# A change to a kernel

A Trainium2 kernel in raw Bass. Each change is traced through the code before it is run; then its result is given, and at the end why.

## The inputs

From the reference program:

~~~python
kernel_name = 'mk_xattn_seq_d1_seqx_r2_9f31bb'
~~~

The reference program's inputs, by name, type and shape:

~~~text
x: float32 [16, 512, 512]
ctx_1024: float32 [16, 512, 512]
L0_xattn_wq: float32 [512, 512]
L0_xattn_wk: float32 [512, 512]
L0_xattn_wv: float32 [512, 512]
L0_xattn_bq: float32 [512]
L0_xattn_bk: float32 [512]
L0_xattn_bv: float32 [512]
L0_xattn_wo: float32 [512, 512]
L0_xattn_bo: float32 [512]
L0_xattn_ln1_g: float32 [512]
L0_xattn_ln1_b: float32 [512]
L0_xattn_ln2_g: float32 [512]
L0_xattn_ln2_b: float32 [512]
L0_xattn_w1: float32 [512, 2048]
L0_xattn_b1: float32 [2048]
L0_xattn_w2: float32 [2048, 512]
L0_xattn_b2: float32 [512]
~~~

## The kernel

This version passes the check below. Parts that the changes do not touch are left out, as marked.

~~~python
from contextlib import ExitStack
import concourse.bass as bass
from concourse import mybir
from concourse.alu_op_type import AluOpType as ALU
ACT = mybir.ActivationFunctionType
F32 = mybir.dt.float32
F32R = mybir.dt.float32r
BF16 = mybir.dt.bfloat16
P = 128
EPS = 1e-5
MASKED = 3.0e38
HEADS = 16
BANKS_S = 2
BANKS_D = 3
SLOTS_S = 4
LAG = 3
POS = [0, 1, 3, 2]
def tile_of(k):
    if k < 4:
        return 0, k, (0, 1)
    return 1, (k - 4) // 2, (2 + (k - 4) % 2,)
ACT_MOVES = [(5, 9, 11), (5, 9, 11), (3, 5, 7, 9, 11), (5, 9, 11)]
def act_moves(n):
    g, k = divmod(n, 12)
    return k in ACT_MOVES[g % 4]
ATTENTION_AT = {
    "wq_hi": 0, "wq_lo": 8192, "xnT_hi": 16384, "xnT_lo": 24576, "wk_hi": 32768, "wk_lo": 40960, "cT_hi": 49152,
    "cT_lo": 57344, "wv_hi": 65536, "wv_lo": 73728, "c_raw": 81920, "st_hi": 86016, "st_lo": 90112, "stack": 94208,
    "pT": 126976, "sm": 147456, "v_sb": 155648, "oT_hi": 163840, "oT_lo": 172032, "wo_hi": 180224, "wo_lo": 188416,
    "xt": 196608, "rT": 204800, "bo_row": 206848, "mask": 208896, "vec": 209920, "bqs": 210048, "mins": 210080,
    "sums": 210208, "recips": 210336, "stats": 210464, "mv": 210560, "ve": 210592, "rstd": 210624, "wq_scale": 210656,
    "ident": 210944, "nhalf": 211456}
FEED_AT = {
    "w1_hi": 0, "w1_lo": 28672, "g": 57344, "xn": 73728, "hT": 81920, "b_hi": 90112, "b_lo": 104448, "a_hi": 118784,
    "s_sums": 126976, "spare": 131072, "xr": 135168, "b2_row": 143360, "w2_hi": 145408, "w2_lo": 174080, "a_lo": 202752,
    "vecb": 211520, "statsb": 211648, "mvb": 211744, "veb": 211776, "rstdb": 211808}
def stage_a(nc, x, ctxT, wq, wk, wv, wo, vecs, bo, x1, feed_args):
    B, S, D = x.shape
    HD = D // HEADS
    KT = D // P
    QT = S // P
    NG = HEADS // 4
    TG = 12
# ... lines 44 to 67 stand in the diff
                done = 0
                for k, n in at.items():
                    steps[TG * g + k].append((job, done, done + n))
                    done += n
                assert done == COUNT[job[0]]
        return steps
    assert B > 2
    with ExitStack() as ctx:
        base = -(-nc.sbuf_base // 64) * 64
        def sb(name, shape, dt=F32):
            return nc.alloc_sbuf_tensor_at(name, shape, dt, offset=base + ATTENTION_AT[name])
        def pb(name):
            return ctx.enter_context(nc.psum_tensor(name, [P, 512], F32))
        def sem(name):
            return ctx.enter_context(nc.semaphore(name))
# ... lines 83 to 85 left out
        bqs = sb("bqs", [P, NG])
        wq_scale = sb("wq_scale", [P, KT])
        bo_row = sb("bo_row", [P, D])
        xt = sb("xt", [P, QT, D])
# ... lines 90 to 98 left out
        sm = sb("sm", [P, SLOTS_S, 512])
        pT = sb("pT", [P, 4, 1280])
        rT = sb("rT", [P, 512])
        oT_hi = sb("oT_hi", [P, NG, S], F32R)
        oT_lo = sb("oT_lo", [P, NG, S], F32R)
        mask = sb("mask", [P, 512], BF16)
        ident = sb("ident", [P, P])
        mins = sb("mins", [P, 2, 16])
        sums = sb("sums", [P, 2, 16])
        recips = sb("recips", [P, 2, 16])
# ... lines 109 to 114 left out
        raw = [pT_flat[:, 0:KT * D], pT_flat[:, KT * D:2 * KT * D], sm[:].rearrange("p t n -> p (t n)"),
               pT_flat[:, 0:KT * D]]
        assert SLOTS_S * 512 == KT * D
        bvx = rT[:].rearrange("p (t m) -> p t m", t=KT)
        bank_s = [pb(f"bank_s{i}") for i in range(BANKS_S)]
        bank_t = [pb(f"bank_t{i}") for i in range(2)]
        bank_v = pb("bank_v")
        bank_d = [pb(f"bank_d{i}") for i in range(BANKS_D)]
        vec_in, bo_in = sem("vec_in"), sem("bo_in")
        raw_in = [sem(f"raw_in{i}") for i in range(4)]
        x_in = [sem(f"x_in{t}") for t in range(4)]
        res_in, stored = sem("res_in"), sem("stored")
        c_in = [sem(f"c_in{i}") for i in range(2)]
        stacked = sem("stacked")
        carriers = sem("carriers")
        ready = sem("ready")
        consts, bias_mm, scaled, w_hi_done, w_lo_done, wo_lo_done, bvx_ok, bias_ok = (
            sem(n) for n in ("consts", "bias_mm", "scaled", "w_hi_done", "w_lo_done", "wo_lo_done", "bvx_ok", "bias_ok"))
# ... lines 133 to 140 stand in the diff
        bn_ok, mv_ok, ve_ok, rstd_ok, xn_ok, c_hi_ok, c_done, res_ok = (
            sem(n) for n in ("bn_ok", "mv_ok", "ve_ok", "rstd_ok", "xn_ok", "c_hi_ok", "c_done", "res_ok"))
        def jobs_of(steps):
            order, finished, ends = [], [], {}
            for n, slot in enumerate(steps):
                for job, first, last in slot:
                    if first == 0:
                        order.append((job, n // TG))
                    if last == COUNT[job[0]]:
                        finished.append((job, n // TG))
                    ends[job, n // TG] = n
            return order, finished, ends
        class Iteration:
            def __init__(self, b, start, steps, per_batch=0, first=False, last=False, tail=False):
                self.b, self.start, self.steps, self.per_batch = b, start, steps, per_batch
                self.first, self.last, self.tail = first, last, tail
                self.order, self.finished, self.ends = jobs_of(steps)
            def place(self, job, g):
                if g < 0:
                    return {"V0a": -1}[job]
                return self.order.index((job, g))
            def bank(self, job, g):
                return (self.start + self.place(job, g)) % BANKS_D
            def done(self, job, g):
                return self.b * self.per_batch + (self.start + self.finished.index((job, g)) + 1)
            def bank_wait(self, job, g):
                return self.b * (self.per_batch // BANKS_D) + ((self.start + self.place(job, g)) // BANKS_D + 1)
            def bank_read(self, job, g):
                return self.b * (self.per_batch // BANKS_D) + ((self.start + self.place(job, g)) // BANKS_D + 2)
# ... lines 170 to 173 left out
        pro = Iteration(0, 0, [[(job, 0, COUNT[job[0]])] for job in PRO], first=True)
# ... lines 175 to 178 left out
        def over_batches(eng, body):
            body(Iteration(0, len(PRO), first_plan, first=True))
            with eng.Fori(1, B - 1) as b:
# ... lines 182 to 187 left out
        last_it = Iteration(B - 1, mid_start + (B - 2) * PER, last_plan, last=True)
        tail_it = Iteration(B, last_it.start + count(last_plan), beside([TAIL], False, False), tail=True)
        banks = [bank_v, bank_d[tail_it.bank("O3", 0)], bank_d[tail_it.bank("O1", 0)], bank_d[tail_it.bank("O2", 0)],
                 bank_s[0], bank_s[1], bank_t[0], bank_t[1]]
        def bank_taken(t):
            return d_free[tail_it.bank(f"O{t}", 0)], tail_it.bank_read(f"O{t}", 0)
        feed_sync, feed_tensor, feed_vector, feed_scalar, feed_gpsimd = stage_b(
            nc, base, sem, banks, ident, nhalf, bank_taken, (stored, 64 * B + 16), x1, *feed_args)
        block = ctx.enter_context(nc.Block())
        @block.sync
        def _(sp):
# ... lines 199 to 202 left out
            def load_c(m, fb):
                sp.dma_start(c_raw[:, fb % 2, :], one(c_v, m)[:, fb, :]).then_inc(c_in[fb % 2], 16)
            def stack_parts(it, w, job, g, par, G):
                def copy(part, src):
                    sp.dma_start(stack[32 * part:32 * part + 32, par, w, :, :].bitcast(F32),
                                 src[:, w, :].bitcast(F32)).then_inc(stacked, 16)
                sp.wait_ge(qk_hi, G * 2 + (w + 1))
                for part in ((0, 1), (0, 2))[w]:
                    copy(part, st_hi)
                sp.wait_ge(d_free[it.bank(job, g)], it.bank_read(job, g))
                copy(2 - w, st_lo)
            sp.sem_inc(stored, 16)
            sp.dma_start(vec[:], vecs).then_inc(vec_in, 16)
            def load_x(m, t):
                sp.dma_start(xt[:, t, :], one(x_v, m)[:, t, :]).then_inc(x_in[t], 16)
# ... lines 218 to 227 left out
            sp.dma_start(bo_row[:], bo.partition_broadcast(P)).then_inc(bo_in, 16)
# ... lines 229 to 235 left out
            for w, job in enumerate(("Q0", "K0")):
                stack_parts(pro, w, job, 0, 0, 0)
            def stacks(it, g):
                if g > 0:
                    sp.wait_ge(scored, it.b * TB + TG * g)
                    sp.sem_inc(carriers, 1)
                elif not it.first:
                    sp.wait_ge(scored, it.b * TB)
                    sp.sem_inc(carriers, 1)
                for w, name in enumerate("QK"):
                    stack_parts(it, w, f"{name}{(g + 1) % NG}", g, (g + 1) % 2, it.b * NG + (g + 1))
            def store(it, t):
                g = 0 if it.tail or t == 0 else 1
                sp.wait_ge(d_free[it.bank(f"O{t}", g)], it.bank_read(f"O{t}", g))
                sp.dma_start(one(x1_v, it.b - 1)[:, t, :], xt[:, t, :]).then_inc(stored, 16)
            def body(it):
                b = it.b
                if it.tail:
                    sp.wait_ge(pv_done, B * (2 * NG) + 2)
# ... lines 255 to 258 left out
                if not it.last:
# ... lines 260 to 262 left out
                for g in range(2):
                    stacks(it, g)
                    if it.first and g == 0:
                        sp.wait_ge(dense, pro.done("X3", 0))
                    for t in ((0,), (1, 2, 3))[g]:
# ... lines 268 to 270 left out
                        if not it.last:
                            load_x(b + 1, t)
                stacks(it, 2)
                if not it.last:
# ... lines 275 to 278 left out
                    sp.wait_ge(dense, it.done("X3", 2))
                sp.dma_start(xt[:], one(x_v, b)).then_inc(res_in, 16)
                if not it.last:
                    stacks(it, 3)
                else:
                    sp.wait_ge(dense, it.done("V1b", 2))
                    feed_first()
            over_batches(sp, body)
            sp.wait_ge(stored, 64 * B + 16)
            feed_main()
        @block.tensor
        def _(pe):
            feed_begin, feed_transposes, feed_main = feed_tensor(pe)
            def split_product(out, lh, ll, rh, rl, first, last):
                pe.matmul(out, lh, rh, start=first, stop=False)
                pe.matmul(out, lh, rl, start=False, stop=False)
                return pe.matmul(out, ll, rh, start=False, stop=last)
            def dense_step(it, job, g, i, j):
                kind, bank = job[0], bank_d[it.bank(job, g)]
                if i == 0:
                    pe.wait_ge(d_free[it.bank(job, g)], it.bank_wait(job, g))
                if kind == "X":
                    t, m = int(job[1]), (0 if it is pro else it.b + 1)
                    pe.wait_ge(xn_ok, m * QT + (t + 1))
                    for f in range(KT):
                        mm = pe.transpose(bank[:, P * f:P * f + P], xt[:, t, P * f:P * f + P], ident[:])
                elif kind == "B":
                    pe.wait_ge(bvx_ok, 1)
                    pe.wait_ge(raw_in[3], 16)
# ... lines 308 to 318 stand in the diff
                        pe.wait_ge(wo_lo_done, 1)
                    if i == 0 and job == "O0":
                        pe.wait_ge(oT_done, it.b * NG + 1)
                    if i == 0 and job == "Q0":
                        for m in range(QT - BANKS_D, QT):
                            x, xg = f"X{m}", 0 if it is pro else 2
                            pe.wait_ge(d_free[it.bank(x, xg)], it.bank_read(x, xg))
                    for n in range(i, j):
                        tile, at = divmod(n, 12)
                        kt, part = divmod(at, 3)
                        if job == "K0" and part == 0:
                            pe.wait_ge(c_done, (0 if it is pro else it.b * 4 + 4) + (kt + 1))
                        if kind == "V":
                            kt, tile = n // 6, n // 3 % 2
                        cols, out = slice(P * t, P * t + P), bank[:]
                        if kind == "Q":
                            left, right, rows = w_of[0], xnT, slice(0, S)
                        elif kind == "K":
                            left, right, rows = w_of[1], cT, slice(0, S)
                        elif kind == "V":
                            left, right = cT, w_of[2]
                            cols = slice(P * (2 * t + tile), P * (2 * t + tile) + P)
                            rows = slice(HALF * "ab".index(job[2]), HALF * "ab".index(job[2]) + HALF)
                            out = bank[:, HALF * tile:HALF * tile + HALF]
                        else:
                            left, right, rows = oT, w_of[3], slice(0, D)
                            cols = slice(P * POS[t], P * POS[t] + P)
                        if kind == "V":
                            mm = pe.matmul(out, left[part // 2][:, kt, cols], right[part % 2][:, kt, rows],
                                           start=(n == 0), stop=(n >= 18), skip_group_check=True)
                            if job == "V1b" and n % 6 == 5 and n < 23:
                                mm.then_inc(c_used, 1)
                        else:
                            mm = pe.matmul(out, left[part // 2][:, kt, cols], right[part % 2][:, kt, rows],
                                           start=(at == 0), stop=(at == 11))
                if j == COUNT[kind]:
                    mm.then_inc(dense, 1)
            def score(it, n):
                g, k = divmod(n, TG)
                _, r, qts = tile_of(k)
                if k == 0:
                    pe.wait_ge(stacked, it.b * (96 * NG) + 96 * (g + 1))
                pe.wait_ge(masked, it.b * TB + (n + 1))
                off = 0
                for qt in qts:
                    w = P * (qt + 1)
                    mm = pe.matmul(bank_s[n % BANKS_S][:, off:off + w], stack[0:96, g % 2, 0, r, P * qt:P * qt + P],
                                   stack[0:96, g % 2, 1, r, 0:w], start=True, stop=True)
                    off += w
                mm.then_inc(scored, 1)
# ... lines 369 to 375 stand in the diff
                mm.then_inc(transposed, 1)
            def pv(it, g, pair):
                last_tile = TG * g + (3 if pair == 0 else 11)
# ... lines 379 to 385 stand in the diff
                    pe.wait_ge(d_free[it.bank(name, at)], it.bank_read(name, at))
                if pair == 0:
                    parts = [(0, 0, 256, 0), (1, 256, 128, 128)]
                else:
                    parts = [(0, 384, 256, 256), (1, 640, 256, 256), (2, 896, 256, 256), (3, 1152, 128, 256)]
                for j, at, w, to in parts:
                    for r in range(4):
                        h = 4 * (g % NG) + r
                        mm = pe.matmul(bank_v[32 * r:32 * r + 32, to:to + w], v_sb[:, j, HD * h:HD * h + HD],
                                       pT[:, r, at:at + w], start=(j == 0), stop=(j == len(parts) - 1),
                                       skip_group_check=True)
                mm.then_inc(pv_done, 1)
# ... lines 398 to 400 left out
            pe.sem_inc(transposed, SLOTS_S)
            pe.sem_inc(pv_done, 2)
            pe.wait_ge(vec_in, 16)
            pe.wait_ge(raw_in[0], 16)
            for g in range(NG):
                for kt in range(KT):
                    mm = pe.matmul(bank_s[0][:, g:g + 1], raw[0][:, D * kt + P * g:D * kt + P * g + P],
                                   vec[:, 1, kt:kt + 1], start=(kt == 0), stop=(kt == KT - 1))
            mm.then_inc(bias_mm, 1)
            pe.wait_ge(consts, 1)
            for job in PRO:
                if job == "Q0":
                    pe.wait_ge(w_lo_done, KT)
                if job == "K0":
                    pe.wait_ge(w_lo_done, KT + 1)
                if job == "V0a":
                    pe.wait_ge(w_lo_done, KT + 2)
                dense_step(pro, job, 0, 0, COUNT[job[0]])
            def body(it):
                for n, steps in enumerate(it.steps):
                    g, k = divmod(n, TG)
                    if it.tail and k == FEED_X_AT:
                        pe.wait_ge(masked, B * TB + BANKS_S)
                        for i in range(2):
                            pe.wait_ge(moved[i], B * (TB // 2) + 1)
                        feed_transposes()
                    if not it.tail:
                        score(it, n)
                    for job, i, j in steps:
                        dense_step(it, job, g, i, j)
                    if k == PV1_AT and not (it.first and g == 0):
                        pv(it, g - 1, 1)
                    if k == PV0_AT and not it.tail:
                        pv(it, g, 0)
# ... lines 435 to 441 stand in the diff
            pair, r, qts = tile_of(k)
            eng.wait_ge(transposed, it.b * TB + (n + 1 + SLOTS_S))
            eng.wait_ge(pv_done, it.b * (2 * NG) + (2 * g + pair + 1))
            bank = bank_t[n % 2]
            if pair == 0:
                out, src = pT[:, r, 0:384], bank[:, 0:384]
            else:
                qt = qts[0]
                first = 0 if qt == 3 else P
                out = pT[:, r, 384:1280].rearrange("p (c q) -> p c q", q=P)[:, first // P::2, :]
                src = bank[:, 0:P * (qt + 1)].rearrange("p (c q) -> p c q", q=P)
            copy(out, src).then_inc(moved[n % 2], 1)
        @block.vector
        def _(dve):
# ... lines 456 to 458 left out
            def layer_norm_stats(m, t):
                dve.wait_ge(x_in[t], m * 16 + 16)
                V.bn_stats(stats[:, t, :], xt[:, t, :]).then_inc(bn_ok, 1)
                if t < QT - 1:
                    return
                for t in range(QT):
                    dve.wait_ge(bn_ok, m * QT + (t + 1))
                    dve.sem_inc(carriers, 1)
                    V.bn_aggr(mv[:, t, :], stats[:, t, :]).then_inc(mv_ok, 1)
                dve.wait_ge(mv_ok, m * QT + QT)
                V.tensor_scalar(ve[:], mv[:, :, 1], EPS, None, ALU.add).then_inc(ve_ok, 1)
            def normalise(m, t):
                if t == 0:
                    dve.wait_ge(rstd_ok, m + 1)
                V.tensor_scalar(xt[:, t, :], xt[:, t, :], mv[:, t, 0:1], rstd[:, t:t + 1],
                                ALU.subtract, ALU.mult).then_inc(xn_ok, 1)
            def x_low(it, job, g, m):
                t = int(job[1])
                dve.wait_ge(x_hi, m * QT + (t + 1))
                cols = slice(P * t, P * t + P)
                V.tensor_tensor(xnT_lo[:, :, cols], bank_d[it.bank(job, g)][:].rearrange("p (f c) -> p f c", f=KT),
                                xnT_hi[:, :, cols].bitcast(F32), ALU.subtract).then_inc(d_free[it.bank(job, g)], 1)
            def qk_low(it, job, g, G):
# ... lines 482 to 484 left out
                V.scalar_tensor_tensor(st_lo[:, w, :], bank_d[bank][:], bias, st_hi[:, w, :].bitcast(F32),
                                       ALU.add, ALU.subtract).then_inc(d_free[bank], 1)
            def mask_and_max(it, n):
                g, k = divmod(n, TG)
                _, r, qts = tile_of(k)
                dve.wait_ge(scored, it.b * TB + (n + 1))
                dve.wait_ge(transposed, it.b * TB + (n + 1))
                dve.sem_inc(carriers, 1)
                off = 0
                for qt in qts:
                    w = P * (qt + 1)
                    c = 4 * POS[qt] + r
                    op = V.tensor_tensor_reduce(sm[:, n % SLOTS_S, off:off + w], bank_s[n % BANKS_S][:, off:off + w],
                                                mask[:, 512 - w:512], 1.0, 0.0, ALU.add, ALU.min,
# ... lines 499 to 510 stand in the diff
                dve.sem_inc(d_free[i], 1)
            dve.wait_ge(vec_in, 16)
            V.tensor_copy(bvx, vec[:, 4, :].unsqueeze(2).to_broadcast([P, KT, P])).then_inc(bvx_ok, 1)
            V.tensor_scalar(wq_scale[:], vec[:, 0, :], -SCALE, None, ALU.mult).then_inc(scaled, 1)
            def wq_low(kt):
                dve.wait_ge(w_hi_done, kt + 1)
                V.scalar_tensor_tensor(w_lo[0][:, kt, :], raw[0][:, D * kt:D * kt + D], wq_scale[:, kt:kt + 1],
                                       w_hi[0][:, kt, :].bitcast(F32), ALU.mult, ALU.subtract).then_inc(w_lo_done, 1)
            for t in range(QT):
                layer_norm_stats(0, t)
# ... lines 521 to 526 left out
            def weight_low(i, done):
                dve.wait_ge(w_hi_done, KT + i)
                V.tensor_tensor(w_lo[i][:].rearrange("p t n -> p (t n)"), raw[i],
                                w_hi[i][:].rearrange("p t n -> p (t n)").bitcast(F32),
                                ALU.subtract).then_inc(done, 1)
            for t in range(QT):
                x_low(pro, f"X{t}", 0, 0)
            dve.wait_ge(bias_mm, 1)
            V.tensor_tensor(bqs[:], bank_s[0][:, 0:NG], vec[:, 2, :], ALU.add).then_inc(bias_ok, 1)
            dve.wait_ge(bias_ok, 1)
            V.tensor_scalar(bqs[:], bqs[:], -SCALE, None, ALU.mult).then_inc(scaled, 1)
            weight_low(1, w_lo_done)
            dve.wait_ge(scaled, 2)
            qk_low(pro, "Q0", 0, 0)
            weight_low(2, w_lo_done)
            qk_low(pro, "K0", 0, 0)
            dve.wait_ge(dense, pro.done("B", 0))
            dve.wait_ge(bo_in, 16)
            V.tensor_tensor(bo_row[:], bank_d[pro.bank("B", 0)][:], bo_row[:],
                            ALU.add).then_inc(d_free[pro.bank("B", 0)], 1)
            weight_low(3, wo_lo_done)
            dve.wait_ge(consts, 2)
            def body(it):
                for n in range(len(it.steps) + it.tail):
                    g, k = divmod(n, TG)
                    if (n > LAG and not it.tail or n <= LAG and not it.first) and not act_moves(n - LAG - 1):
# ... lines 553 to 567 stand in the diff
                        for t in range(QT):
                            feed_normalise(0, t)
                        feed_w1(0, 0, 0)
                    if it.tail and n == 6:
                        feed_w1(0, 0, 1)
                    if it.tail and n == 7:
                        feed_w1(0, 0, 2)
                        feed_w1(0, 0, 3)
                    if it.tail and n == 8:
                        feed_h_low(0, "B11")
                        feed_h_sum(0, "T1")
                        feed_h_sum(0, "T3")
                    if it.tail and n == 9:
# ... lines 581 to 584 left out
                    if it.tail and n == 10:
# ... lines 586 to 588 left out
                    if it.tail and n == 11:
                        feed_w1(1, 1, 1)
                        feed_w1(1, 1, 2)
                    if not it.last and not it.tail:
# ... lines 593 to 598 left out
                    for job, jg in it.ended(n - 1):
                        if job[0] in "QK":
                            qk_low(it, job, jg, it.b * NG + (jg + 1))
                    for job, jg in it.ended(n):
                        if job[0] == "O":
                            t, bank = int(job[1]), it.bank(job, jg)
                            dve.wait_ge(dense, it.done(job, jg))
                            dve.wait_ge(res_ok, it.b * QT + (t + 1 - QT))
                            V.tensor_tensor(xt[:, t, :], bank_d[bank][:], xt[:, t, :],
                                            ALU.add).then_inc(d_free[bank], 1)
# ... lines 609 to 612 left out
        def _(act):
            A = nc.scalar
            feed_begin, feed_x_high, feed_w1_high, feed_h_high, feed_main = feed_scalar(act)
            feed_begin()
            def x_high(it, job, g):
                t = int(job[1])
                act.wait_ge(dense, it.done(job, g))
                A.copy(xnT_hi[:, :, P * t:P * t + P],
                       bank_d[it.bank(job, g)][:].rearrange("p (f c) -> p f c", f=KT)).then_inc(x_hi, 1)
            def qk_high(it, job, g, G):
                w, hg, bank = "QK".index(job[0]), int(job[1]), it.bank(job, g)
                act.wait_ge(dense, it.done(job, g))
                if it is not pro:
                    act.wait_ge(stacked, G * 96)
                bias = bqs[:, hg:hg + 1] if w == 0 else vec[:, 3, hg:hg + 1]
                A.activation(st_hi[:, w, :], bank_d[bank][:], ACT.Identity, bias=bias,
                             scale=1.0).then_inc(qk_hi, 1)
            def v_copy(it, job, g):
                t, half, bank = int(job[1]), "ab".index(job[2]), it.bank(job, g)
                act.wait_ge(dense, it.done(job, g))
                ahead = 1 if g == NG - 1 else 0
                if not (it.first and not ahead):
                    act.wait_ge(pv_done, it.b * (2 * NG) + (2 * NG * (ahead - 1) + 4 * half + 6))
                A.copy(v_sb[:, 2 * t:2 * t + 2, HALF * half:HALF * half + HALF],
                       bank_d[bank][:].rearrange("p (t c) -> p t c", t=2)).then_inc(d_free[bank], 1)
            def exponential(it, n):
                g, k = divmod(n, TG)
                _, r, qts = tile_of(k)
                act.wait_ge(masked, it.b * TB + (n + 1 + BANKS_S))
                off = 0
                for qt in qts:
                    w = P * (qt + 1)
                    c = 4 * POS[qt] + r
                    row = sm[:, n % SLOTS_S, off:off + w]
                    op = A.activation(row, row, ACT.Exp, bias=mins[:, g % 2, c:c + 1], scale=-1.0,
# ... lines 648 to 659 stand in the diff
            def weight_high(i):
                act.wait_ge(raw_in[i], 16)
                A.copy(w_hi[i][:].rearrange("p t n -> p (t n)"), raw[i]).then_inc(w_hi_done, 1)
            act.wait_ge(scaled, 1)
            act.wait_ge(raw_in[0], 16)
            for kt in range(KT):
                A.activation(w_hi[0][:, kt, :], raw[0][:, D * kt:D * kt + D], ACT.Identity, bias=0.0,
                             scale=wq_scale[:, kt:kt + 1]).then_inc(w_hi_done, 1)
            weight_high(1)
            for t in range(QT):
                x_high(pro, f"X{t}", 0)
            weight_high(2)
            act.wait_ge(scaled, 2)
            qk_high(pro, "Q0", 0, 0)
            qk_high(pro, "K0", 0, 0)
            weight_high(3)
            v_copy(pro, "V0a", 0)
            def body(it):
                for n in range(len(it.steps)):
                    g, k = divmod(n, TG)
                    x_ended = any(job[0] == "X" for job, _ in it.ended(n))
                    if (n > LAG and not it.tail or n <= LAG and not it.first) and act_moves(n - LAG - 1):
                        move_tile(act, A.copy, it, n - LAG - 1)
                    for job, jg in it.ended(n):
                        if job[0] == "V" and x_ended:
                            v_copy(it, job, jg)
                    for job, jg in it.ended(n):
                        if job[0] == "X":
                            x_high(it, job, jg)
# ... lines 689 to 696 stand in the diff
                        if job[0] in "QK":
                            qk_high(it, job, jg, it.b * NG + (jg + 1))
                        if job[0] == "V" and not x_ended:
                            v_copy(it, job, jg)
                    if it.tail and n == 1:
                        feed_w1_high(0, 0, ["A11"])
                    if it.tail and n == 3:
                        feed_w1_high(0, 0, ["A22"])
                    if it.tail and n == 4:
                        feed_w1_high(0, 0, ["A12"])
                    if it.tail and n == 5:
                        feed_w1_high(0, 0, ["S1", "S3"])
                    if it.tail and n == 7:
# ... lines 710 to 715 left out
                    if it.tail and n == 8:
                        for name in ("B11", "B21", "B22"):
                            feed_h_high(name)
                    if it.tail and n == 9:
                        for name in ("T1", "T3", "T2"):
                            feed_h_high(name)
                    if it.tail and n == 10:
                        feed_h_high("T4")
                        feed_w1_high(1, 1, ["A11", "A22", "A12"])
                    if it.tail and n == 11:
                        feed_w1_high(1, 1, ["S1", "S3", "S2", "S4"])
            over_batches(act, body)
            act.wait_ge(dense, tail_it.done("O3", 0))
            feed_main()
        @block.gpsimd
        def _(pool):
            G_ = nc.gpsimd
            feed_inverse_root, feed_main = feed_gpsimd(pool)
            def context(m, fb):
                pool.wait_ge(c_in[fb % 2], m * 32 + 16 * (fb // 2 + 1))
                pool.sem_inc(carriers, 1)
                G_.tensor_copy(cT_hi[:, fb, :], c_raw[:, fb % 2, :]).then_inc(c_hi_ok, 1)
                pool.wait_ge(c_hi_ok, m * 4 + (fb + 1))
                G_.tensor_tensor(out=cT_lo[:, fb, :], in0=c_raw[:, fb % 2, :], in1=cT_hi[:, fb, :].bitcast(F32),
                                 op=ALU.subtract).then_inc(c_done, 1)
# ... lines 741 to 761 stand in the diff
            G_.memset(nhalf[:], -0.5).then_inc(ready, 1)
            pool.wait_ge(ready, 3)
            G_.affine_select(out=ident[:], in_=ident[:], compare_op=ALU.is_equal, fill=0.0, base=0,
                             pattern=[[-1, P]], channel_multiplier=1).then_inc(consts, 1)
            G_.affine_select(out=mask[:, 384:512], in_=mask[:, 384:512], compare_op=ALU.is_ge, fill=MASKED, base=0,
                             pattern=[[-1, P]], channel_multiplier=1).then_inc(consts, 1)
            inverse_root(0)
# ... lines 769 to 802 stand in the diff
    B, S, D = x1.shape
    F = w1.shape[1]
    KT = D // P
    QT = S // P
    C = S // 2
    assert D == S and F == 4 * D and KT == 4
    STEPS = [(0, 0), (0, 1), (0, 2), (0, 3), (0, 4), (0, 5), (1, 0), (0, 6),
             (1, 1), (1, 2), (1, 3), (1, 4), (1, 5), (1, 6)]
    X_AFTER = {8: 0, 9: 1, 10: 2, 11: 3}
    COPIES = [(0, "P1"), (0, "P5"), (0, "U2"), (1, "P1"), (1, "P5"), (1, "U2")]
    ADDS = [(0, "C11"), (0, "C12"), (0, "C22"), (1, "C11"), (1, "C12"), (1, "C22")]
# ... lines 814 to 836 left out
    sums = sb("s_sums", [P, 4, C])
# ... lines 838 to 852 left out
    carriers = sem("carriersb")
    vec_in, b2_in = sem("vecb_in"), sem("b2_in")
    raw_in = [sem(f"rawb_in{i}") for i in range(4)]
    xn_in, xr_in, b_in, b_stored, stored = (sem(n) for n in ("xn_in", "xr_in", "b_in", "b_stored", "out_stored"))
    w_hi_ok, w_sum_ok, w_lo_ok = (sem(n) for n in ("w_hi_ok", "w_sum_ok", "w_lo_ok"))
    bn_ok, mv_ok, ve_ok, rstd_ok, xn_ok = (sem(n) for n in ("bnb_ok", "mvb_ok", "veb_ok", "rstdb_ok", "xnb_ok"))
    x_t, hT_ok = sem("x_t"), sem("hT_ok")
    b_hi_ok, b_sum_ok, b_lo_ok = (sem(n) for n in ("b_hi_ok", "b_sum_ok", "b_lo_ok"))
    step1, copied, added, gelu = (sem(n) for n in ("step1", "copied", "added", "gelu"))
    a_hi_ok, a_sum_ok, a_lo_ok = (sem(n) for n in ("a_hi_ok", "a_sum_ok", "a_lo_ok"))
    step2, summed, xr_ok = (sem(n) for n in ("step2", "summed", "xr_ok"))
# ... lines 864 to 873 left out
    sums_rows = sums[:].rearrange("p a c -> p (a c)").rearrange("p (t n) -> p t n", t=2)
# ... lines 875 to 901 left out
    def sync(sp):
# ... lines 903 to 916 left out
        def begin():
            sp.sem_inc(stored, 32)
# ... lines 919 to 933 left out
        def body(c, ph, first, last, ahead=False):
# ... lines 935 to 955 left out
            if ph == 1 and not last or ph == 0 and last:
                sp.wait_ge(step1, at(c, STEPS, (1, 6)))
                sp.wait_ge(b_stored, 32 * B)
# ... lines 959 to 969 left out
        def main():
# ... lines 971 to 979 left out
            sp.wait_ge(stored, 64 * B + 32)
        return begin, first_loads, second_loads, main
    def tensor(pe):
        def x_transpose(m, f, bank):
            if f == 0:
                pe.wait_ge(xn_ok, m * QT + QT)
            for t in range(QT):
                mm = pe.transpose(bank[:, P * t:P * t + P], xn[:, t, P * f:P * f + P], ident[:])
            mm.then_inc(x_t, 1)
# ... lines 989 to 994 left out
        def layer1(c, ph, first, d, at_place):
# ... lines 996 to 999 left out
            if d == 0 and ph == 1 and at_place == 0:
                pe.wait_ge(b_in, (c - B) * 32 + 32)
# ... lines 1002 to 1021 left out
            for m in range(2):
                cols = slice(P * (2 * d + m), P * (2 * d + m) + P)
                for kt in range(2):
                    mm = block_product(bank[:, C * m:C * m + C], w1_hi[:, at_place, kt, cols],
                                       w1_lo[:, at_place, kt, cols], b_hi[:, at_place, kt, :],
                                       b_lo[:, at_place, kt, :], at_place < 3 and m == 0 and kt == 0)
            mm.then_inc(step1, 1)
        def layer2(c, ph, first, k):
# ... lines 1030 to 1047 left out
            for h in range(2):
# ... lines 1049 to 1051 left out
                for kt in (2 * h, 2 * h + 1):
                    for t in range(2):
                        rows = slice(P * t, P * t + P)
                        mm = block_product(bank[:, C * t:C * t + C], a_hi[:, k % 2, kt, rows],
                                           a_lo[:, k % 2, kt, rows], w2_hi[:, k, kt, :], w2_lo[:, k, kt, :],
                                           k in (0, 1, 3) and kt == 0 and t == 0)
                mm.then_inc(step2, 1)
        def begin():
            pe.sem_inc(step1, len(STEPS))
            pe.sem_inc(step2, len(HALVES))
# ... lines 1062 to 1085 left out
    def vector(dve):
        V = nc.vector
        def layer_norm_stats(m, t):
# ... lines 1089 to 1093 left out
            for t in range(QT):
                dve.wait_ge(bn_ok, m * QT + (t + 1))
                dve.sem_inc(carriers, 1)
                V.bn_aggr(mv[:, t, :], stats[:, t, :]).then_inc(mv_ok, 1)
            dve.wait_ge(mv_ok, m * QT + QT)
            V.tensor_scalar(ve[:], mv[:, :, 1], EPS, None, ALU.add).then_inc(ve_ok, 1)
        def normalise(m, t):
            if t == 0:
                dve.wait_ge(rstd_ok, m + 1)
            V.tensor_scalar(xn[:, t, :], xn[:, t, :], mv[:, t, 0:1], rstd[:, t:t + 1],
                            ALU.subtract, ALU.mult).then_inc(xn_ok, 1)
        def low(out_, value, high, sem_):
            V.tensor_tensor(out_, value, high.bitcast(F32), ALU.subtract).then_inc(sem_, 1)
        def w1_parts(u, part, stage):
# ... lines 1108 to 1113 left out
            if stage == 0:
                operand_low("A11")
                operand_low("A22")
                V.tensor_tensor(q["A22"], q["A21"], q["A22"], ALU.add).then_inc(w_sum_ok, 1)
# ... lines 1118 to 1168 left out
        def add(c, d, name):
            place, bank, copy = {"C11": (2, bank_z, "P1"), "C12": (4, bank_y, "U2"), "C22": (5, bank_x[d], "P5")}[name]
            dve.wait_ge(copied, at(c, COPIES, (d, copy)))
            dve.wait_ge(step1, at(c, STEPS, (d, place)))
            V.tensor_tensor(g_block(d, name), bank[:].rearrange("p (m s) -> p m s", m=2), g_block(d, name),
                            ALU.add).then_inc(added, 1)
        def a_sum(c, name, h):
            s = sums[:, 2 * h:2 * h + 2, :]
            if name == "S1":
                dve.wait_ge(gelu, at(c, GELUS, (h, "C22")))
                V.tensor_tensor(s, g_block(h, "C12"), g_block(h, "C22"), ALU.add).then_inc(a_sum_ok, 1)
# ... lines 1180 to 1192 left out
        def add_b2(c, first, t):
# ... lines 1194 to 1197 left out
            V.tensor_tensor(xr[:, t, :], xr[:, t, :], b2_row[:], ALU.add).then_inc(xr_ok, 1)
        def sum_out(c, ph, k):
# ... lines 1200 to 1202 left out
            if k == 0:
                if ph == 1:
                    dve.wait_ge(xr_ok, (c - B) * QT + QT)
# ... lines 1206 to 1211 left out
            V.tensor_tensor(o, bank[:].rearrange("p (t n) -> p t n", t=2), o, ALU.add).then_inc(summed, 1)
        def begin():
            for s, n in ((b_sum_ok, 4), (b_lo_ok, 7), (added, len(ADDS)), (a_sum_ok, len(A_SUMS)), (a_lo_ok, len(A_LOW)),
                         (summed, len(OUTPUTS))):
                dve.sem_inc(s, n)
# ... lines 1217 to 1324 left out
    def scalar(act):
        A = nc.scalar
        def x_high(m, f, bank):
            act.wait_ge(x_t, m * KT + (f + 1))
            A.activation(hT[:, f, :], bank[:], ACT.Identity, bias=vec[:, KT + f:KT + f + 1],
                         scale=vec[:, f:f + 1]).then_inc(hT_ok, 1)
        def w1_high(u, part, names):
            q = w1_quarters(raw1[u])
            cols = slice(C * part, C * part + C)
            for name in names:
                if name == "A11":
                    act.wait_ge(raw_in[u % 4], 32 * (u // 4) + 32)
                    if u >= 4:
                        act.wait_ge(step1, at(B - 1, STEPS, (part, 6)))
                if name in S_SUMS:
                    act.wait_ge(w_sum_ok, 4 * u + (S_SUMS.index(name) + 1))
                A.copy(w1_hi[:, PLACE1_A.index(name), :, cols], q[S_AT[name]]).then_inc(w_hi_ok, 1)
        def t_high(n, q, hi, hi_ok, sum_ok, name):
            if name in T_SUMS:
                act.wait_ge(sum_ok, n * 4 + (T_SUMS.index(name) + 1))
            A.copy(hi(name), q[T_AT[name]]).then_inc(hi_ok, 1)
        def w2_high(u, part, names):
            kts = slice(2 * part, 2 * part + 2)
            for name in names:
                if name == "B11":
                    act.wait_ge(raw_in[u % 4], 32 * (u // 4) + 32)
                    if u >= 4:
                        act.wait_ge(step2, at(B - 1, HALVES, (6, part)))
# ... lines 1353 to 1358 left out
        def copy(c, d, name):
            place, bank, to = {"P1": (0, bank_x[d], "C11"), "P5": (1, bank_y, "C22"), "U2": (3, bank_x[d], "C12")}[name]
            act.wait_ge(step1, at(c, STEPS, (d, place)))
            A.copy(g_block(d, to), bank[:].rearrange("p (m s) -> p m s", m=2)).then_inc(copied, 1)
# ... lines 1363 to 1374 left out
        def a_high(c, k, h):
# ... lines 1376 to 1383 left out
            A.copy(a_part(a_hi, k, h), a_source(k, h)).then_inc(a_hi_ok, 1)
        def begin():
            for s, n in ((b_hi_ok, 7), (copied, len(COPIES)), (gelu, len(GELUS)), (a_hi_ok, len(A_HIGH))):
                act.sem_inc(s, n)
# ... lines 1388 to 1476 left out
    def gpsimd(pool):
        G_ = nc.gpsimd
        def inverse_root(m):
            pool.wait_ge(ve_ok, m + 1)
            G_.tensor_tensor(out=rstd[:], in0=ve[:], in1=nhalf[:], op=ALU.pow).then_inc(rstd_ok, 1)
# ... lines 1482 to 1487 left out
def build(nc, x, ctxT, wq, wk, wv, wo, vecs_a, bo, w1, w2, vecs_b, b2, out):
    x1 = nc.dram_tensor("x1_scratch", tuple(x.shape), F32).ap()
    b_scratch = nc.dram_tensor("b_scratch", (x.shape[0], 2, P, 14 * 256), F32).ap()
    stage_a(nc, x, ctxT, wq, wk, wv, wo, vecs_a, bo, x1, (b_scratch, w1, w2, vecs_b, b2, out))
def kernel(x, ctx_1024, **w):
# ... lines 1493 to 1496 left out
    D = x.shape[-1]
# ... lines 1498 to 1524 left out
~~~

## The check

Each version is built for the chip and then run in the instruction-level simulator with its race detector on. The run must end, and the outputs must be finite and agree with the reference within bounds. A version can fail by a data race, a semaphore race, a deadlock, NaN or inf, wrong values, a read of memory that it has not written, or a refusal by the build. The simulator fills memory that was never written with NaN and refuses most reads of bytes that still belong to an earlier tile.

## Change 1, to the kernel above

~~~diff
--- before.py
+++ after.py
@@ -44,24 +44,24 @@
     TB = NG * TG
     SCALE = float(HD) ** -0.5
     HALF = D // 2
-    COUNT = {"X": 4, "Q": 12, "K": 12, "V": 24, "R": 4, "O": 12, "B": 4}
+    COUNT = {"X": 4, "Q": 12, "K": 12, "V": 24, "O": 12, "B": 4, "N": 1}
     PRO = ["X0", "X1", "X2", "X3", "Q0", "K0", "B", "V0a"]
     BESIDE = [
-        [("Q1", {0: 6, 1: 6}), ("K1", {2: 6, 3: 6}), ("V1a", {4: 6, 6: 6, 7: 6, 8: 6}), ("R", {5: 4}), ("O0", {10: 6, 11: 6})],
-        [("Q2", {0: 6, 1: 6}), ("K2", {2: 6, 3: 6}), ("R", {4: 4}), ("O1", {4: 6, 6: 6}), ("O2", {7: 6, 8: 6}), ("O3", {9: 5, 10: 7})],
-        [("Q3", {0: 6, 1: 6}), ("K3", {2: 6, 3: 6}), ("R", {4: 4}), ("V0b", {4: 8, 5: 8, 6: 8}), ("X0", {7: 4}), ("V1b", {7: 9, 8: 9, 9: 6}),
+        [("Q1", {0: 6, 1: 6}), ("K1", {2: 6, 3: 6}), ("V1a", {4: 6, 6: 6, 7: 6, 8: 6}), ("O0", {10: 6, 11: 6})],
+        [("Q2", {0: 6, 1: 6}), ("K2", {2: 6, 3: 6}), ("N", {3: 1}), ("O1", {4: 6, 6: 6}), ("O2", {7: 6, 8: 6}), ("O3", {9: 5, 10: 7})],
+        [("Q3", {0: 6, 1: 6}), ("K3", {2: 6, 3: 6}), ("V0b", {4: 8, 5: 8, 6: 8}), ("X0", {7: 4}), ("V1b", {7: 9, 8: 9, 9: 6}),
          ("X1", {8: 4}), ("X2", {9: 4}), ("X3", {10: 4})],
-        [("Q0", {0: 6, 1: 6}), ("K0", {2: 6, 3: 6}), ("R", {4: 4}), ("V0a", {4: 4, 6: 4, 7: 4, 8: 4, 10: 4, 11: 4})],
+        [("Q0", {0: 6, 1: 6}), ("K0", {2: 6, 3: 6}), ("V0a", {4: 4, 6: 4, 7: 4, 8: 4, 10: 4, 11: 4})],
     ]
-    TAIL = [("R", {5: 4}), ("O0", {8: 12}), ("O1", {9: 12}), ("O2", {10: 12}), ("O3", {11: 12})]
-    R_AT, PV1_AT, PV0_AT, O_PROD_AT, O_HIGH_AT, O_HIGH_LATE = 4, 5, 9, 6, 7, 11
+    TAIL = [("O0", {8: 12}), ("O1", {9: 12}), ("O2", {10: 12}), ("O3", {11: 12})]
+    PV1_AT, PV0_AT, O_OUT_AT, O_HIGH_AT, O_HIGH_LATE = 5, 9, 6, 7, 11
     FEED_X_AT = 6
     STATS_AT, NORMALISE_AT = ((1, 8), (1, 11), (2, 1), (2, 4)), ((2, 5), (2, 6), (2, 6), (2, 7))
     def beside(groups, first, last):
         steps = [[] for _ in range(TG * len(groups))]
         for g, jobs in enumerate(groups):
             for job, at in jobs:
-                if job == "R" and first and g == 0 or job[0] == "O" and first:
+                if job[0] == "O" and first:
                     continue
                 if last and (job[0] == "X" or job in ("Q0", "K0", "V0a")):
                     continue
@@ -133,8 +133,8 @@
         scored, masked, probs, transposed, pv_done = (
             sem(n) for n in ("scored", "masked", "probs", "transposed", "pv_done"))
         moved = [sem(f"moved{i}") for i in range(2)]
-        recip_ok, rexp_ok, o_prod, oT_hi_ok, oT_done = (
-            sem(n) for n in ("recip_ok", "rexp_ok", "o_prod", "oT_hi_ok", "oT_done"))
+        recip_ok, p_scaled, o_out, oT_hi_ok, oT_done = (
+            sem(n) for n in ("recip_ok", "p_scaled", "o_out", "oT_hi_ok", "oT_done"))
         dense = sem("dense")
         d_free = [sem(f"d_free{i}") for i in range(BANKS_D)]
         qk_hi, x_hi, c_used = sem("qk_hi"), sem("x_hi"), sem("c_used")
@@ -308,11 +308,8 @@
                     for kt in range(KT):
                         mm = pe.matmul(bank[:], bvx[:, kt, :], raw[3][:, D * kt:D * kt + D],
                                        start=(kt == 0), stop=(kt == KT - 1))
-                elif kind == "R":
-                    pe.wait_ge(rexp_ok, it.b * NG + g)
-                    for c in range(QT):
-                        mm = pe.transpose(bank[:, P * c:P * c + P],
-                                          rT[:, P * c:P * c + P], ident[:])
+                elif kind == "N":
+                    mm = pe.transpose(bank[:, 0:P], ident[:], ident[:])
                 else:
                     t = int(job[1])
                     if i == 0 and job == "O0" and not it.tail:
@@ -369,7 +366,7 @@
             def p_transpose(it, n):
                 k = n % TG
                 _, r, qts = tile_of(k)
-                pe.wait_ge(probs, it.b * TB + (n + 1))
+                pe.wait_ge(p_scaled, it.b * TB + (n + 1))
                 pe.wait_ge(moved[n % 2], it.b * (TB // 2) + (n // 2 + 1))
                 for c in range(sum(qt + 1 for qt in qts)):
                     mm = pe.transpose(bank_t[n % 2][:, P * c:P * c + P], sm[:, n % SLOTS_S, P * c:P * c + P], ident[:])
@@ -379,7 +376,7 @@
                 for i in range(2):
                     pe.wait_ge(moved[i], it.b * (TB // 2) + ((last_tile + 1) // 2 + 1))
                 if pair == 0:
-                    pe.wait_ge(o_prod, it.b * NG + (g + 1))
+                    pe.wait_ge(o_out, it.b * NG + (g + 1))
                 if g in (0, 2):
                     name = f"V{pair}{'ab'[g // 2]}"
                     at = {"V0a": -1, "V1a": 0, "V0b": 2, "V1b": 2}[name]
@@ -435,7 +432,7 @@
                     if n >= LAG and not it.tail or n < LAG and not it.first:
                         p_transpose(it, n - LAG)
             over_batches(pe, body)
-            pe.wait_ge(o_prod, B * NG + 1)
+            pe.wait_ge(o_out, B * NG + 1)
             feed_main()
         def move_tile(eng, copy, it, n):
             g, k = divmod(n, TG)
@@ -499,12 +496,19 @@
                                                 mins[:, g % 2, c:c + 1])
                     off += w
                 op.then_inc(masked, 1)
-            def o_product(it, g):
-                dve.wait_ge(d_free[it.bank("R", g + 1)], it.bank_read("R", g + 1))
+            def reciprocal(it, n):
+                g, k = divmod(n, TG)
+                _, r, qts = tile_of(k)
+                c = 4 * POS[qts[0]] + r
+                at = slice(c, c + 5, 4) if len(qts) == 2 else slice(c, c + 1)
+                dve.wait_ge(probs, it.b * TB + (n + 1))
+                V.reciprocal(recips[:, g % 2, at], sums[:, g % 2, at]).then_inc(recip_ok, 1)
+            def o_out_of_bank(it, g):
+                dve.wait_ge(oT_done, it.b * NG + (g + 1))
                 dve.wait_ge(pv_done, it.b * (2 * NG) + (2 * g + 4))
-                V.tensor_tensor(rT[:], bank_v[:], rT[:], ALU.mult).then_inc(o_prod, 1)
+                V.tensor_copy(rT[:], bank_v[:]).then_inc(o_out, 1)
             dve.sem_inc(masked, BANKS_S)
-            dve.sem_inc(o_prod, 1)
+            dve.sem_inc(o_out, 1)
             for i in range(2):
                 dve.sem_inc(moved[i], 1)
             for i in range(BANKS_D):
@@ -553,15 +557,17 @@
                         move_tile(dve, V.tensor_copy, it, n - LAG - 1)
                     if not it.tail:
                         mask_and_max(it, n)
+                    if not (it.first and n == 0) and not (it.tail and n > 0):
+                        reciprocal(it, n - 1)
                     for job, jg in it.ended(n):
+                        if job[0] == "N":
+                            dve.wait_ge(dense, it.done(job, jg))
+                            dve.sem_inc(d_free[it.bank(job, jg)], 1)
                         if job[0] == "X":
                             x_low(it, job, jg, it.b + 1)
                     beside_previous = g < NG and not (it.first and g == 0) and n < len(it.steps)
-                    if k == 1 and beside_previous:
-                        dve.wait_ge(probs, it.b * TB + TG * g)
-                        V.reciprocal(recips[:, (g - 1) % 2, :], sums[:, (g - 1) % 2, :]).then_inc(recip_ok, 1)
-                    if k == O_PROD_AT and beside_previous:
-                        o_product(it, g - 1)
+                    if k == O_OUT_AT and beside_previous:
+                        o_out_of_bank(it, g - 1)
                     if it.last and g == NG - 1 and 7 <= k < 7 + QT:
                         feed_stats(0, k - 7)
                     if it.tail and n == 2:
@@ -648,12 +654,8 @@
                                       accum_out=sums[:, g % 2, c:c + 1])
                     off += w
                 op.then_inc(probs, 1)
-            def r_copy(it, g):
-                bank = it.bank("R", g + 1)
-                act.wait_ge(dense, it.done("R", g + 1))
-                A.copy(rT[:], bank_d[bank][:]).then_inc(d_free[bank], 1)
             def o_high(it, g):
-                act.wait_ge(o_prod, it.b * NG + (g + 2))
+                act.wait_ge(o_out, it.b * NG + (g + 2))
                 if g == 0 and not it.first:
                     act.wait_ge(dense, it.done("O3", 1))
                 A.copy(oT_hi[:, g % NG, :], rT[:]).then_inc(oT_hi_ok, 1)
@@ -689,8 +691,6 @@
                     if not it.tail:
                         exponential(it, n)
                     if not (it.first and g == 0):
-                        if k == R_AT:
-                            r_copy(it, g - 1)
                         if k == (O_HIGH_LATE if g == 1 else O_HIGH_AT):
                             o_high(it, g - 1)
                     for job, jg in it.ended(n):
@@ -741,21 +741,26 @@
             def inverse_root(m):
                 pool.wait_ge(ve_ok, m + 1)
                 G_.tensor_tensor(out=rstd[:], in0=ve[:], in1=nhalf[:], op=ALU.pow).then_inc(rstd_ok, 1)
-            def expand(it, g):
-                pool.wait_ge(recip_ok, it.b * NG + (g + 1))
-                pool.wait_ge(oT_done, it.b * NG + (g + 1))
+            def scale(it, n):
+                g, k = divmod(n, TG)
+                _, r, qts = tile_of(k)
+                pool.wait_ge(recip_ok, it.b * TB + (n + 1))
                 pool.sem_inc(carriers, 1)
-                G_.tensor_copy(rT[:].rearrange("p (c r d) -> p c r d", c=4, r=4), recips[:, g % 2, :].rearrange("p (c r) -> p c r", c=4).unsqueeze(3)
-                               .to_broadcast([P, 4, 4, HD])).then_inc(rexp_ok, 1)
+                off = 0
+                for qt in qts:
+                    w = P * (qt + 1)
+                    c = 4 * POS[qt] + r
+                    row = sm[:, n % SLOTS_S, off:off + w]
+                    op = G_.tensor_scalar(out=row, in0=row, scalar1=recips[:, g % 2, c:c + 1], scalar2=None, op0=ALU.mult)
+                    off += w
+                op.then_inc(p_scaled, 1)
             def o_low(it, g):
                 pool.wait_ge(oT_hi_ok, it.b * NG + (g + 1))
                 G_.tensor_tensor(out=oT_lo[:, g % NG, :], in0=rT[:], in1=oT_hi[:, g % NG, :].bitcast(F32),
                                  op=ALU.subtract).then_inc(oT_done, 1)
-            def residual(b):
+            def residual(b, t):
                 pool.wait_ge(res_in, b * 16 + 16)
-                for t in range(QT):
-                    G_.tensor_tensor(out=xt[:, t, :], in0=xt[:, t, :], in1=bo_row[:],
-                                     op=ALU.add).then_inc(res_ok, 1)
+                G_.tensor_tensor(out=xt[:, t, :], in0=xt[:, t, :], in1=bo_row[:], op=ALU.add).then_inc(res_ok, 1)
             pool.sem_inc(oT_done, 1)
             G_.memset(ident[:], 1.0).then_inc(ready, 1)
             G_.memset(mask[:], 0.0).then_inc(ready, 1)
@@ -769,34 +774,33 @@
             pool.wait_ge(xn_ok, QT)
             for fb in range(KT):
                 context(0, fb)
+            pool.wait_ge(d_free[pro.bank("B", 0)], pro.bank_read("B", 0))
+            RESIDUAL_AT = {2: 0, 3: 1, 5: 2, 6: 3}
+            O_LOW_AT = {7: -1, 23: 0, 31: 1, 43: 2}
+            CONTEXT_AT = {32: 0, 33: 1, 35: 2, 36: 3}
             def body(it):
-                if not it.first:
-                    expand(it, -1)
+                if it.tail:
                     o_low(it, -1)
-                if it.tail:
-                    residual(B - 1)
+                    for t in range(QT):
+                        residual(B - 1, t)
                     return
-                expand(it, 0)
-                o_low(it, 0)
-                expand(it, 1)
-                if not it.last:
-                    inverse_root(it.b + 1)
-                o_low(it, 1)
-                if not it.last:
-                    for fb in range(KT):
+                for n in range(TB):
+                    scale(it, n)
+                    if n in RESIDUAL_AT and not it.first:
+                        residual(it.b - 1, RESIDUAL_AT[n])
+                    if n in O_LOW_AT and not (it.first and n == 7):
+                        o_low(it, O_LOW_AT[n])
+                    if n == 26 and not it.last:
+                        inverse_root(it.b + 1)
+                    if n in CONTEXT_AT and not it.last:
+                        fb = CONTEXT_AT[n]
                         if fb < KT - 1:
                             pool.wait_ge(c_used, it.b * (KT - 1) + (fb + 1))
                         else:
                             pool.wait_ge(dense, it.done("V1b", 2))
                         context(it.b + 1, fb)
-                expand(it, 2)
-                o_low(it, 2)
-                if it.first:
-                    pool.wait_ge(d_free[pro.bank("B", 0)], pro.bank_read("B", 0))
                 if it.last:
                     feed_inverse_root(0)
-                else:
-                    residual(it.b)
             over_batches(pool, body)
             feed_main()
 def stage_b(nc, base, sem, banks, ident, nhalf, bank_taken, x1_stored, x1, b_scratch, w1, w2, vecs, b2, out):
~~~

### Trace

1. The hunks, in order.
- Plan: the `R` jobs go, `N` (1 matmul) joins group 1 at slot 3, and `R_AT` and `O_PROD_AT` give way to `O_OUT_AT`.
- Semaphores: `rexp_ok` and `o_prod` give way to `p_scaled` and `o_out`; `recip_ok` stays.
- PE `dense_step`: `N` transposes `ident` into 128 columns of its dense bank.
- PE `p_transpose` waits on `p_scaled` instead of `probs`; `pv` and the PE end wait on `o_out`.
- DVE: a per-tile `reciprocal`, plus `o_out_of_bank` (bank_v to rT); a bare `d_free` increment for `N`.
- ACT: `r_copy` goes; `o_high` waits on `o_out`.
- Pool: `scale` on `sm` replaces `expand`; `residual` goes per t and moves into the next batch; `o_low`, `inverse_root` and `context` take fixed tile places; the wait for B moves to the prologue.

2. Does the bank rotation still close over a batch? `bank_wait` uses `per_batch // BANKS_D`. The old mid plan has 5+6+9+4 = 24 jobs, the new one 4+6+8+3 = 21. Both are multiples of 3, so `N` is a filler. The first plan lacks the four O jobs: 17, starting at 8, so mid starts at 25. `place("V0a", -1)` is -1, and V0a is still the last job opened in group 3 and in PRO. The `count` and `PER` lines are left out.

3. Mid places: Q1 0, K1 1, V1a 2, O0 3, Q2 4, K2 5, N 6, O1 7, O2 8, O3 9, Q3 10, K3 11, V0b 12, X0 13, V1b 14, X1 15, X2 16, X3 17, Q0 18, K0 19, V0a 20. Each needs the job three places back freed:
- N (slot 15) needs O0, added by DVE in slot 11.
- O1 (16) needs Q2, `qk_low` in DVE slot 14.
- O3 (21) needs N, freed in DVE slot 15.
- V0b (28) needs O3, DVE slot 22.
- X1 (32) needs V0b, ACT slot 30.
- X2 (33) needs X0, DVE slot 31.
- X3 (34) needs V1b, ACT slot 33, where `v_copy` precedes `exponential`.

Every free lies in an earlier slot.

4. Can the bare `dve.sem_inc(d_free[...])` for N overtake another free of that bank? PE starts N only after `bank_wait`, that is, after the previous free; DVE waits `dense >= it.done("N", 1)` first. N is appended after K2 in slot 15 and finishes after it, matching `finished`. The next job on the bank waits for this increment. The increments on each bank are a chain. N's data is never read, and O3 overwrites it with `start`. The output is fp32 in PSUM and the operand is fp32 SBUF, which is legal.

5. Reciprocal counts. At DVE slot n, `reciprocal(it, n - 1)` runs; `first` skips n=0, and `tail` runs only n=0. So `recip_ok` reaches b*48+n+1 after tile n. At n=0 of a later batch the index is -1: divmod gives g=-1, k=11, g%2=1, c=4*POS[3]+3=11, the same cell as group 3's tile 11. The `probs` wait is b*48+0, meaning all earlier tiles. Pair tiles use `slice(c, c + 5, 4)`: r and r+4, which match `4 * POS[qt] + r` for qt 0 and 1; r=3 ends at 8 of 16.

6. Does the chain deadlock over four `sm` slots? `mask_and_max(n)` needs `transposed >= n+1`; with 4 preset that is tile n-4, transposed at PE slot n-1. That needs `scale(n-4)`, which needs `reciprocal(n-4)` in DVE slot n-3, which needs ACT's tile n-4. All are earlier. Across batches, tile 47 gets its reciprocal at slot 0 of the next body after `mask_and_max(0)`, and PE transposes it at slot 2. In the tail no mask runs, so slot 0 gives it directly.

7. DVE slot n now waits on ACT's exponential(n-1). Could ACT be held by PE work that needs DVE slot n? ACT slot 31 handles X0 before its exponential; X0 needs `normalise` from DVE slot 29. Slot 34's X3 needs slot 31. ACT's o_high(0) at n=23 waits O3 of PE slot 22 and the bank copy of DVE slot 18. `qk_high` waits the stacks that PE already needed at k=0. No cycle appears.

8. Is the data race-free on `sm`, `sums` and `recips`? ACT writes sm and sums, `probs` orders DVE, `recip_ok` orders Pool, `p_scaled` orders PE, and `transposed` orders DVE's next write. Reuse of `recips` and `sums` at tile n+24 comes after DVE waited for tile n+20's transpose, far past `scale(n)`. For two-part tiles only the last Pool instruction increments. A Pool instruction completes when all eight cores have signalled, and each core runs its share of instructions in turn, so its completion covers the first row too. The Trainium skill warns that Pool cores do not wait for each other between instructions; here each works in place on its own partitions.

9. rT and bank_v. `o_out_of_bank(g)` waits `oT_done >= 4b+g+1`; with preset 1 that is `o_low(g-1)`, which followed `oT_hi_ok`, so both readers of rT are done. `pv_done >= 8b+2g+4` with preset 2 covers both pairs of g. PE's pair 0 of g waits `o_out >= 4b+g+1`, meaning g-1 was copied. `bvx` in rT was read by B, and DVE waited for B in its prologue. The copy reads PSUM on DVE, which is permitted.

10. Pool's fixed places:
- o_low(-1) after scale(7): ACT o_high(-1) in slot 7, DVE copy in slot 6, pv in PE slot 5. PE's O0 in slot 10 waits `oT_done >= 4b+1`, met there; scale(7) needs DVE slot 8 only.
- o_low(0) at 23, (1) at 31, (2) at 43 match ACT's 23, 31, 43.
- inverse_root at 26 waits `ve_ok` from DVE slot 28, whose mask needs only scale(24); `normalise` at 29 follows.
- context 0..3 after 32, 33, 35, 36: `c_used` reaches 3 in PE slot 32 and V1b ends at 33. K0 in slots 38 and 39 needs them; scale(36) needs only DVE slot 37.

11. Residual: `residual(it.b - 1, t)` waits res_in 16b, the load made in the previous body. DVE's O waits `res_ok >= 4(b-1)+t+1`. The last body covers B-2 and the tail covers B-1. bo_row is guarded by the prologue wait: B is place 6, bank 0, value 6//3+2 = 4 = preset, X0, X3, B. DVE's path to it needs from Pool only work issued before the wait, the contexts among it.

12. Values: each row is multiplied by the reciprocal of its own sum before transposing, and P·V then needs no later factor. `tensor_scalar` on Pool has SBUF operands and an fp32 per-partition scalar, which is legal. In the tail, `a_lo` covers recips and rT; the chain p_scaled, transposed, moved and o_out comes before it as far as printed. Left-out feed lines are not judged.

13. Nothing found fails. The riskiest access is Pool's in-place write on `sm`, closed by `pe.wait_ge(p_scaled, it.b * TB + (n + 1))` and DVE's `transposed` wait. The remaining doubt lies in unseen count and feed lines. The forecast is a pass.

Verdict before the run: it passes the check (chance of passing: 85 in 100).

### Result

The version passed the check. It also gave the right result on a Trainium2 chip.

## Why change 1 passed

A near version failed with a semaphore race:

~~~text
SemaphoreRace: PE (I-943) increments semaphore 137:dense from 13 to 14 and is not ordered after Activation (I-8529)'s wait for it >= 12, which can be met by PE (I-911) (incremented it to 12) and also by this update: on hardware the wait may pass after either.
~~~

From that version to this one:

~~~diff
--- before.py
+++ after.py
@@ -310,6 +310,5 @@
                                        start=(kt == 0), stop=(kt == KT - 1))
                 elif kind == "N":
-                    pe.sem_inc(dense, 1)
-                    return
+                    mm = pe.transpose(bank[:, 0:P], ident[:], ident[:])
                 else:
                     t = int(job[1])
~~~

The place that could most easily have broken is the filler job `N`. In the first batch `dense` is 8 after `PRO`; Q1, K1 and V1a make 9, 10 and 11, Q2 makes 12, K2 makes 13 and N makes 14.

The near version raised the 14 with `pe.sem_inc(dense, 1)`. The message says that this update (I-943, 13 to 14) can also meet Activation's wait for 12, which PE's I-911 meets. That wait is likely `qk_high` for Q2; the message does not name the job. The Trainium skill's PSUM page gives the rule: a sequencer instruction waits only until earlier work is dispatched, so its increment can fire while a matmul is in flight. An early count would let a wait pass before its bank is finished.

Here `mm = pe.transpose(bank[:, 0:P], ident[:], ident[:])` makes N an engine instruction, and `mm.then_inc(dense, 1)` rides on its completion. The TensorE page says that matmuls complete in program order, so 14 follows 13 and 12. The written columns are harmless: `bank_wait` guards the bank, nobody reads N's result, and the next job on the bank starts afresh there: O3, or V0b in the first batch, which has no O jobs. DVE's bare `d_free` increment is safe because it follows `dve.wait_ge(dense, it.done(job, jg))`. Damage on a chip from the near version: not run.

The trace in hindsight. The forecast was right. One detail is too narrow: step 4 says that O3 overwrites N's data, but the first plan has no O jobs, so there the next job on N's bank is V0b (places 5 and 8), which also begins with `start`. Step 4 comes nearest to the deciding point: it follows N's bank, the `d_free` chain and the legality of the transpose. It does not ask whether N's own `dense` increment is ordered after the earlier ones, so the risk that the near version exposes was left unexamined, although the code satisfies it. Steps 2 and 3 recount correctly: 24 old jobs, 21 new, 17 in the first plan, mid starting at 25. The counts of steps 9 to 11 also hold. Step 2 rested on the left-out `count` and `PER` lines, and step 12 on left-out feed lines. The pass settles both doubts for the simulator run, and the chip's right result agrees.

To carry over. When a filler job is added to a TensorE stream whose shared semaphore counts finished matmuls, check that its increment is attached to an engine instruction and not to a bare `sem_inc`, which can fire while earlier matmuls are still in flight unless it is ordered after their increments; an increment ordered after the waits themselves is safe too.
